# Per-tensor completion semaphores for the graph input loads, and a reordered first load

A Trainium2 kernel in raw Bass, reviewed for correctness before it was run.

## The reference

~~~python
import numpy as np
import jax
import jax.numpy as jnp
def _softmax(x, axis=-1):
    return jax.nn.softmax(x, axis=axis)
def _gelu(x):
    return jax.nn.gelu(x, approximate=True)
def _silu(x):
    return jax.nn.silu(x)
def _sigmoid(x):
    return jax.nn.sigmoid(x)
def _layernorm(x, axis=-1, eps=1e-05):
    m = jnp.mean(x, axis=axis, keepdims=True)
    v = jnp.var(x, axis=axis, keepdims=True)
    return (x - m) / jnp.sqrt(v + eps)
def _scatter_add(tgt, idx, src, axis=0):
    return tgt.at[idx].add(src)
def _segment_sum(src, seg, n):
    return jax.ops.segment_sum(src, seg, n)
kernel_name = 'mk_adj_resnorm_d4_adj_r2_8dc669'
def setup_inputs(seed: int=0):
    np.random.seed(seed)
    _w = jnp.asarray
    def _rec_inputs():
        import jax
        import jax.numpy as jnp
        _gk = jax.random.key(seed)
        x = -0.0003929 + 0.9999 * jax.random.normal(jax.random.fold_in(_gk, 1), (32, 256, 256), jnp.float32)
        _a = jax.random.bernoulli(jax.random.fold_in(_gk, 2), 0.0625, (32, 256, 256))
        _a = jnp.logical_or(_a, jnp.eye(256, dtype=bool))
        _af = _a.astype(jnp.float32)
        _af = _af * jax.random.uniform(jax.random.fold_in(_gk, 3), (32, 256, 256), jnp.float32, 0.05, 1)
        adj = _af
        _nm = jnp.ones((32, 256), dtype=bool)
        nodemask = _nm
        return (x, adj, nodemask)
    x, adj, nodemask = _rec_inputs()
    def _L0_gnn_setup():
        import jax, jax.numpy as jnp
        import numpy as np
        EPS = 1e-06
        key = jax.random.key(seed)
        k1, k2, k3 = jax.random.split(key, 3)
        B, N, F, O = (8, 2048, 256, 256)
        x = jax.random.normal(k1, (B, N, F), dtype=jnp.float32)
        adj = jax.random.uniform(k2, (B, N, N), dtype=jnp.float32)
        W = jax.random.normal(k3, (O, 2 * F), dtype=jnp.float32) * (1.0 / np.sqrt(2 * F))
        return {'x': x, 'adj': adj, 'W': W}
    _L0_gnn_all = _L0_gnn_setup()
    _L0_gnn_in = {k: v for k, v in _L0_gnn_all.items() if k in ('W',)}
    del _L0_gnn_all
    def _L1_gnn_setup():
        import jax, jax.numpy as jnp
        import numpy as np
        B, N, F_IN, F_HID, F_OUT = (32, 512, 256, 256, 256)
        def _gcn_layer(x, adj, W, b):
            support = jnp.einsum('bnf,fh->bnh', x, W)
            return jnp.einsum('bnm,bmh->bnh', adj, support) + b
        key = jax.random.key(seed)
        ks = jax.random.split(key, 8)
        def xavier(k, fan_in, fan_out):
            bound = float(np.sqrt(6.0 / (fan_in + fan_out)))
            return jax.random.uniform(k, (fan_in, fan_out), jnp.float32, -bound, bound)
        return {'batch_graph': jax.random.normal(ks[0], (B, N, F_IN), jnp.float32), 'adj': jax.random.uniform(ks[1], (B, N, N), jnp.float32), 'W1': xavier(ks[2], F_IN, F_HID), 'b1': jnp.zeros((F_HID,), jnp.float32), 'W2': xavier(ks[3], F_HID, F_HID), 'b2': jnp.zeros((F_HID,), jnp.float32), 'W3': xavier(ks[4], F_HID, F_OUT), 'b3': jnp.zeros((F_OUT,), jnp.float32)}
    _L1_gnn_all = _L1_gnn_setup()
    _L1_gnn_in = {k: v for k, v in _L1_gnn_all.items() if k in ('W1', 'b1', 'W2', 'b2', 'W3', 'b3')}
    del _L1_gnn_all
    def _L2_gnn_setup():
        import jax, jax.numpy as jnp
        import numpy as np
        HEADS = 8
        DIM_HEAD = 64
        LA = 0.33
        LD = 0.33
        LG = 0.33
        key = jax.random.key(seed)
        ks = jax.random.split(key, 6)
        B, N, D = (4, 512, 256)
        inner = HEADS * DIM_HEAD
        x = jax.random.normal(ks[0], (B, N, D), jnp.float32)
        mask = jax.random.uniform(ks[1], (B, N)) < 0.9
        adjacency_mat = (jax.random.uniform(ks[2], (B, N, N)) < 0.05).astype(jnp.float32)
        distance_mat = jax.random.uniform(ks[3], (B, N, N), jnp.float32) * 5.0
        W_qkv = jax.random.normal(ks[4], (D, inner * 3), jnp.float32) * 0.02
        W_out = jax.random.normal(ks[5], (inner, D), jnp.float32) * 0.02
        b_out = jnp.zeros((D,), jnp.float32)
        return {'x': x, 'mask': mask, 'adjacency_mat': adjacency_mat, 'distance_mat': distance_mat, 'W_qkv': W_qkv, 'W_out': W_out, 'b_out': b_out}
    _L2_gnn_all = _L2_gnn_setup()
    _L2_gnn_in = {k: v for k, v in _L2_gnn_all.items() if k in ('W_qkv', 'W_out', 'b_out')}
    del _L2_gnn_all
    def _L3_gnn_setup():
        import jax, jax.numpy as jnp
        import numpy as np
        IN_DIM = 256
        ATT_DIM = 64
        B, N = (4, 2048)
        key = jax.random.key(seed)
        k1, k2, k3, k4 = jax.random.split(key, 4)
        x = jax.random.normal(k1, (B, N, IN_DIM), dtype=jnp.float32)
        adj_matrix = (jax.random.uniform(k2, (B, N, N)) < 0.05).astype(jnp.float32)
        W_qk = jax.random.normal(k3, (2 * ATT_DIM, IN_DIM), dtype=jnp.float32) / np.sqrt(IN_DIM)
        W_v = jax.random.normal(k4, (IN_DIM, IN_DIM), dtype=jnp.float32) / np.sqrt(IN_DIM)
        return {'x': x, 'adj_matrix': adj_matrix, 'W_qk': W_qk, 'W_v': W_v}
    _L3_gnn_all = _L3_gnn_setup()
    _L3_gnn_in = {k: v for k, v in _L3_gnn_all.items() if k in ('W_qk', 'W_v')}
    del _L3_gnn_all
    return {'x': x, 'adj': adj, 'nodemask': nodemask, 'L0_gnn_W': _L0_gnn_in['W'], 'L1_gnn_W1': _L1_gnn_in['W1'], 'L1_gnn_b1': _L1_gnn_in['b1'], 'L1_gnn_W2': _L1_gnn_in['W2'], 'L1_gnn_b2': _L1_gnn_in['b2'], 'L1_gnn_W3': _L1_gnn_in['W3'], 'L1_gnn_b3': _L1_gnn_in['b3'], 'L2_gnn_W_qkv': _L2_gnn_in['W_qkv'], 'L2_gnn_W_out': _L2_gnn_in['W_out'], 'L2_gnn_b_out': _L2_gnn_in['b_out'], 'L3_gnn_W_qk': _L3_gnn_in['W_qk'], 'L3_gnn_W_v': _L3_gnn_in['W_v']}
def reference(x, adj, nodemask, L0_gnn_W, L1_gnn_W1, L1_gnn_b1, L1_gnn_W2, L1_gnn_b2, L1_gnn_W3, L1_gnn_b3, L2_gnn_W_qkv, L2_gnn_W_out, L2_gnn_b_out, L3_gnn_W_qk, L3_gnn_W_v):
    import jax
    import jax.numpy as jnp
    def _L0_gnn_ref(x, adj, W):
        import jax, jax.numpy as jnp
        import numpy as np
        EPS = 1e-06
        deg = jnp.sum(adj, axis=-1, keepdims=True)
        agg = jnp.einsum('bij,bjf->bif', adj, x) / jnp.maximum(deg, EPS)
        cat = jnp.concatenate([x, agg], axis=2)
        out = jnp.einsum('bnf,of->bno', cat, W)
        return jax.nn.relu(out)
    def _L1_gnn_ref(batch_graph, adj, W1, b1, W2, b2, W3, b3):
        import jax, jax.numpy as jnp
        import numpy as np
        B, N, F_IN, F_HID, F_OUT = (32, 512, 256, 256, 256)
        def _gcn_layer(x, adj, W, b):
            support = jnp.einsum('bnf,fh->bnh', x, W)
            return jnp.einsum('bnm,bmh->bnh', adj, support) + b
        x = jax.nn.relu(_gcn_layer(batch_graph, adj, W1, b1))
        x = jax.nn.relu(_gcn_layer(x, adj, W2, b2))
        out = _gcn_layer(x, adj, W3, b3)
        return out
    def _L2_gnn_ref(x, mask, adjacency_mat, distance_mat, W_qkv, W_out, b_out):
        import jax, jax.numpy as jnp
        import numpy as np
        HEADS = 8
        DIM_HEAD = 64
        LA = 0.33
        LD = 0.33
        LG = 0.33
        B, N, _ = x.shape
        scale = DIM_HEAD ** (-0.5)
        qkv = (x @ W_qkv).reshape(B, N, HEADS, 3, DIM_HEAD)
        q, k, v = (jnp.transpose(qkv[..., i, :], (0, 2, 1, 3)) for i in range(3))
        dots = jnp.einsum('bhid,bhjd->bhij', q, k) * scale
        big = jnp.finfo(dots.dtype).max
        m2 = mask[:, None, :, None] & mask[:, None, None, :]
        dots = jnp.where(m2, dots, -big)
        attn = jax.nn.softmax(dots, axis=-1) * LA
        adj = jnp.where(m2, adjacency_mat[:, None], 0.0)
        dist = jnp.where(m2, distance_mat[:, None], big)
        attn = attn + LG * adj + LD * jnp.exp(-dist)
        out = jnp.einsum('bhij,bhjd->bhid', attn, v)
        out = jnp.transpose(out, (0, 2, 1, 3)).reshape(B, N, HEADS * DIM_HEAD)
        return out @ W_out + b_out
    def _L3_gnn_ref(x, adj_matrix, W_qk, W_v):
        import jax, jax.numpy as jnp
        import numpy as np
        IN_DIM = 256
        ATT_DIM = 64
        B, N = (4, 2048)
        qk = jnp.einsum('bnd,ed->bne', x, W_qk)
        q, k = jnp.split(qk, 2, axis=-1)
        v = jnp.einsum('bnd,ed->bne', x, W_v)
        inv_scale = 1.0 / ATT_DIM ** 0.5
        scores = jnp.einsum('bnd,bmd->bnm', q, k) * inv_scale
        w = jnp.sum(scores * adj_matrix, axis=-1, keepdims=True)
        w = jax.nn.softmax(w, axis=1)
        return w * v
    x = _layernorm(x + _L0_gnn_ref(x, adj, L0_gnn_W), axis=-1)
    x = _layernorm(x + _L1_gnn_ref(x, adj, L1_gnn_W1, L1_gnn_b1, L1_gnn_W2, L1_gnn_b2, L1_gnn_W3, L1_gnn_b3), axis=-1)
    x = _layernorm(x + _L2_gnn_ref(x, nodemask, adj, adj, L2_gnn_W_qkv, L2_gnn_W_out, L2_gnn_b_out), axis=-1)
    x = _layernorm(x + _L3_gnn_ref(x, adj, L3_gnn_W_qk, L3_gnn_W_v), axis=-1)
    return x
_drawn_inputs = setup_inputs
def setup_inputs(seed=0):
    import zlib
    import numpy as np
    out = dict(_drawn_inputs(seed))
    spreads = {'L1_gnn_b1': (0.0, 0.1),
     'L1_gnn_b2': (0.0, 0.8),
     'L1_gnn_b3': (0.0, 2.0),
     'L2_gnn_b_out': (0.0, 0.8)}
    factors = {'L3_gnn_W_qk': 8.0, 'L3_gnn_W_v': 8.0}
    for name, (base, spread) in spreads.items():
        noise = np.random.default_rng([zlib.crc32(name.encode()), seed]).standard_normal(out[name].shape)
        drawn = base * np.exp(spread * noise) if base else spread * noise
        out[name] = jnp.asarray(drawn.astype(out[name].dtype))
    for name, factor in factors.items():
        out[name] = (out[name] * factor).astype(out[name].dtype)
    return out
~~~

## The kernel before

This version passed the check below.

Parts that the change does not touch are left out, as marked.

~~~python
from contextlib import ExitStack
import numpy as np
import concourse.bass as bass
from concourse import mybir
F32 = mybir.dt.float32
F32R = mybir.dt.float32r
ALU = mybir.AluOpType
ACT = mybir.ActivationFunctionType
AX = mybir.AxisListType
def graph_blocks_kernel(nc, x, adj, nodemask, L0_W, L1_W1, L1_b1, L1_W2, L1_b2, L1_W3, L1_b3,
                        L2_Wqkv, L2_Wout, L2_bout, L3_Wqk, L3_Wv, out):
    G, N, F = x.shape
    P = 128
    NT = N // P
    FT = F // P
    D = 64
    HEADS = L2_Wout.shape[0] // D
    PAIRS = HEADS // 2
    INNER = HEADS * D
    LN_EPS, DEG_EPS = 1e-5, 1e-6
    MIX = 0.33
    QK_SCALE = D ** -0.5
    BIG = 2.0 ** 100
    L3C = 2 * D + F
    assert (N, F, PAIRS, G % 2) == (256, 256, 4, 0)
    by_node = "g (n p) f -> g p n f"
    x_d, adj_d, out_d = (a.rearrange(by_node, p=P) for a in (x, adj, out))
    ctx = ExitStack()
    with ctx:
        def sb(name, shape, dt=F32):
            return ctx.enter_context(nc.sbuf_tensor(name, shape, dt))
        def sem(name):
            return ctx.enter_context(nc.semaphore(name))
        def sems(name, n=2):
            return [sem(f"{name}_{i}") for i in range(n)]
        w0_raw = sb("w0_raw", [P, F // P, 2 * F])
        w123_raw = sb("w123_raw", [P, 3, FT, F])
        work = sb("work", [P, 2, 2 * NT * 2 * N])
        wqkv_raw = work[:, :, 0:3 * INNER]
        wout_raw = sb("wout_raw", [P, PAIRS, F])
        wqk3_raw = sb("wqk3_raw", [P, F])
        wv3_raw = sb("wv3_raw", [P, FT, F])
        b1_col = sb("b1_col", [P, FT])
        b2_col = sb("b2_col", [P, FT])
        b3_row = sb("b3_row", [P, F])
        bout_row = sb("bout_row", [P, F])
        ident = sb("ident", [P, P])
        one = sb("one", [1, 1])
        minus_half = sb("minus_half", [P, NT])
        eps = sb("eps", [P, NT])
        w0 = [sb(f"w0_{s}", [P, FT, 2 * F], F32R) for s in "hl"]
        w123 = [sb(f"w123_{s}", [P, 3, FT, F], F32R) for s in "hl"]
        wqkv = [sb(f"wqkv_{s}", [P, FT, 3, INNER], F32R) for s in "hl"]
        wout = [sb(f"wout_{s}", [P, PAIRS, F], F32R) for s in "hl"]
        w3 = [sb(f"w3_{s}", [P, FT, L3C], F32R) for s in "hl"]
        mask_all_u8 = sb("mask_all_u8", [G, N], nodemask.dtype)
        mask_all = sb("mask_all", [G, N])
        mask_col = sb("mask_col", [P, NT, G])
        big_col = sb("big_col", [P, NT, G])
        mask_row = sb("mask_row", [P, 2, N], nodemask.dtype)
        x_sb = sb("x_sb", [P, 2, NT, F])
        adj_sb = sb("adj_sb", [P, 2, NT, N])
        exp_adj = sb("exp_adj", [P, NT, N])
        adj_junk = sb("adj_junk", [P, NT, N])
        deg = sb("deg", [P, NT])
        rdeg = sb("rdeg", [P, NT])
        extra = sb("extra", [P, 2, NT, N])
        minus_big = sb("minus_big", [P, 2, NT, N])
        adjT = [sb(f"adjT_{s}", [P, 2, NT, N], F32R) for s in "hl"]
        fT = [sb(f"fT_{s}", [P, FT, N], F32R) for s in "hl"]
        sup = [sb(f"sup_{s}", [P, NT, F], F32R) for s in "hl"]
        self_part = sb("self_part", [P, NT, F])
        x1_pre = sb("x1_pre", [P, NT, F])
        x1 = sb("x1", [P, NT, F])
        x1_b3 = sb("x1_b3", [P, NT, F])
        hid = sb("hid", [P, FT, N])
        hidT = [sb(f"hidT_{s}", [P, FT, N], F32R) for s in "hl"]
        x2_pre = sb("x2_pre", [P, NT, F])
        x2 = sb("x2", [P, NT, F])
        x2_bout = sb("x2_bout", [P, 2, NT, F])
        x2T = [sb(f"x2T_{s}", [P, FT, N], F32R) for s in "hl"]
        v_sb = sb("v_sb", [P, NT, INNER])
        qkT = [sb(f"qkT_{s}", [P, 2, 2, N], F32R) for s in "hl"]
# ... lines 84 to 90 left out
        x3 = sb("x3", [P, NT, F])
        x3T = [sb(f"x3T_{s}", [P, FT, N], F32R) for s in "hl"]
        qkv3 = sb("qkv3", [P, NT, L3C])
        k3 = sb("k3", [P, NT, 2, D], F32R)
        gate_junk = sb("gate_junk", [P, NT, 2, D])
        gate = sb("gate", [P, NT])
        gate_max = sb("gate_max", [1, 1])
        gate_shift = sb("gate_shift", [1, 1])
        gate_sum = sb("gate_sum", [1, 1])
        gate_rsum = sb("gate_rsum", [1, 1])
        gate_exp = sb("gate_exp", [1, N])
        gate_prob = sb("gate_prob", [1, N])
        gate_col = sb("gate_col", [P, NT])
        x4_pre = sb("x4_pre", [P, NT, F])
        y_sb = sb("y_sb", [P, 2, NT, F])
        bn = sb("bn", [P, 4, NT, 6])
        mv = sb("mv", [P, 4, NT, 2])
        rstd = sb("rstd", [P, 4, NT])
        psum = ctx.enter_context(nc.psum_tensor("psum", [P, 8, 512], F32))
        XT = 6
        ADJT = 2
        SUP0 = 1
        SELF = 7
        AGG = 2
        X1T = 0
        GCN = 5
        X2T = 6
        VALUES = 2
        Y = 2
        X3T = 4
        PROJ3 = 2
        ADJK = 3
        GATE_ROW = 4
        GATE_COL = 3
        SUP = (1, 6, 2)
        HID = (6, 5)
        QK = (6, 5, 5, 6)
        SCORES = (0, 6, 4, 4)
        PROBT = ((0, 0), (7, 0), (1, 2), (4, 1))
        PV = (3, 7, 0, 1)
        W0T, W3T, MASK = 0, 2, 4
        def bank(n):
            return psum[:, n]
        def bank2(n):
            return psum[:, n:n + 2]
        def halves(ap):
            return ap.rearrange("p (a b) -> p a b", a=2)
        (dma_mask, dma_w0, dma_w123, dma_w3, dma_wqkv, dma_wout, dma_biases) = (
            sem(n) for n in ("dma_mask", "dma_w0", "dma_w123", "dma_w3", "dma_wqkv", "dma_wout", "dma_biases"))
        dma_graph, dma_out = sems("dma_graph"), sems("dma_out")
        pool_const, pool_ident = sem("pool_const"), sem("pool_ident")
        pool_var, pool_rstd = sems("pool_var", 4), sems("pool_rstd", 4)
        (pe_mask, pe_w0, pe_w3, pe_xT, pe_adjT, pe_sup0, pe_self, pe_agg, pe_x1T, pe_gcn, pe_x2T, pe_v,
         pe_qk, pe_scores, pe_probT, pe_pv, pe_y, pe_x3T, pe_proj3, pe_adjk, pe_gate_row, pe_gate_col) = (
            sem(n) for n in ("pe_mask", "pe_w0", "pe_w3", "pe_xT", "pe_adjT", "pe_sup0", "pe_self", "pe_agg",
                             "pe_x1T", "pe_gcn", "pe_x2T", "pe_v", "pe_qk", "pe_scores", "pe_probT", "pe_pv",
                             "pe_y", "pe_x3T", "pe_proj3", "pe_adjk", "pe_gate_row", "pe_gate_col"))
        pe_sup, pe_hid = sems("pe_sup", 3), sems("pe_hid")
        (act_w, act_mask, act_mask_fp, act_xT, act_adjT, act_deg, act_exp_adj, act_minus_big, act_sup0, act_self,
         act_x1T, act_x2T, act_v, act_qk, act_exp, act_probT, act_oT, act_x3T, act_qkv3, act_gate_exp,
         act_gate_col) = (
            sem(n) for n in ("act_w", "act_mask", "act_mask_fp", "act_xT", "act_adjT", "act_deg", "act_exp_adj",
                             "act_minus_big", "act_sup0", "act_self", "act_x1T", "act_x2T", "act_v", "act_qk",
                             "act_exp", "act_probT", "act_oT", "act_x3T", "act_qkv3", "act_gate_exp",
                             "act_gate_col"))
        act_sup, act_hid, act_hid_hi = sems("act_sup", 3), sems("act_hid"), sems("act_hid_hi")
        (dve_w, dve_xT, dve_adjT, dve_deg, dve_rdeg, dve_adj_sum, dve_extra, dve_sup0, dve_agg, dve_x1_pre,
         dve_x1_b3, dve_x1T, dve_x2_pre, dve_x2_bout, dve_x2T, dve_qk, dve_scores, dve_rsum, dve_prob, dve_oT,
         dve_x3_pre, dve_x3T, dve_k3_hi, dve_k3, dve_gate, dve_gate_max, dve_gate_shift, dve_gate_rsum,
         dve_gate_prob, dve_x4_pre, dve_y) = (
            sem(n) for n in ("dve_w", "dve_xT", "dve_adjT", "dve_deg", "dve_rdeg", "dve_adj_sum", "dve_extra",
                             "dve_sup0", "dve_agg", "dve_x1_pre", "dve_x1_b3", "dve_x1T", "dve_x2_pre",
                             "dve_x2_bout", "dve_x2T", "dve_qk", "dve_scores", "dve_rsum", "dve_prob", "dve_oT",
                             "dve_x3_pre", "dve_x3T", "dve_k3_hi", "dve_k3", "dve_gate", "dve_gate_max",
                             "dve_gate_shift", "dve_gate_rsum", "dve_gate_prob", "dve_x4_pre", "dve_y"))
        dve_sup, dve_hid, dve_x = sems("dve_sup", 3), sems("dve_hid"), sems("dve_x", 3)
        dve_bn, dve_mv = sems("dve_bn", 4), sems("dve_mv", 4)
        def once(g):
            return min(g + 1, G)
        def nth(g, p):
            return min(PAIRS * g + p + 1, PAIRS * G)
        def nth2(g, p, i):
            return min(2 * (PAIRS * g + p) + i + 1, 2 * PAIRS * G)
        def live(g):
            return 0 <= g < G
        def loaded(g):
            return 48 * (g // 2 + 1)
        def reuse(eng, semaphore, n):
            if n > 0:
                eng.wait_ge(semaphore, n)
        W0, W_LAST, W1, W2, W3TH, W_QKV, W_OUT = 1, 2, 3, 4, 5, 6, 8
        BIAS_DMAS = 4
        FIRST, LAST = -1, G + 5
        block = ctx.enter_context(nc.Block())
        @block.sync
        def _(sp):
            def load(g):
                b = g % 2
                reuse(sp, dve_x1_pre, once(g - 2))
                reuse(sp, pe_adjT, once(g - 2))
                reuse(sp, dve_adj_sum, once(g - 2))
                reuse(sp, act_deg, once(g - 2))
                reuse(sp, dve_extra, once(g - 2))
                reuse(sp, act_minus_big, once(g - 2))
                sp.dma_start(x_sb[:, b], x_d[bass.ds(g, 1)].rearrange("g p n f -> (g p) n f")) \
                    .then_inc(dma_graph[b], 16)
                sp.dma_start(adj_sb[:, b], adj_d[bass.ds(g, 1)].rearrange("g p n f -> (g p) n f")) \
                    .then_inc(dma_graph[b], 16)
                sp.dma_start(mask_row[:, b], nodemask[bass.ds(g, 1)].broadcast_to([P, N])) \
                    .then_inc(dma_graph[b], 16)
            def store(g):
                b = g % 2
                sp.wait_ge(dve_y, once(g))
                sp.dma_start(out_d[bass.ds(g, 1)].rearrange("g p n f -> (g p) n f"), y_sb[:, b]) \
                    .then_inc(dma_out[b], 16)
            sp.dma_start(mask_all_u8[:, :], nodemask).then_inc(dma_mask, 16)
            load(0)
            sp.dma_start(w0_raw[:, :, :], L0_W.rearrange("(n p) f -> p n f", p=P)).then_inc(dma_w0, 16)
            sp.dma_start(wqk3_raw[:, :], L3_Wqk).then_inc(dma_w3, 16)
            sp.dma_start(wv3_raw[:, :, :], L3_Wv.rearrange("(n p) f -> p n f", p=P)).then_inc(dma_w3, 16)
            for i, w in enumerate((L1_W1, L1_W2, L1_W3)):
                sp.dma_start(w123_raw[:, i], w.rearrange("(k p) h -> p k h", p=P)).then_inc(dma_w123, 16)
            sp.dma_start(b1_col[:, :], L1_b1.rearrange("(k p) -> p k", p=P), allow_slow_non_contiguous=True) \
                .then_inc(dma_biases, 16)
            sp.dma_start(b2_col[:, :], L1_b2.rearrange("(k p) -> p k", p=P), allow_slow_non_contiguous=True) \
                .then_inc(dma_biases, 16)
            sp.dma_start(b3_row[:, :], L1_b3.rearrange("(a f) -> a f", a=1).broadcast_to([P, F])) \
                .then_inc(dma_biases, 16)
            sp.dma_start(bout_row[:, :], L2_bout.rearrange("(a f) -> a f", a=1).broadcast_to([P, F])) \
                .then_inc(dma_biases, 16)
            load(1)
            sp.dma_start(wqkv_raw[:, :, :], L2_Wqkv.rearrange("(k p) h -> p k h", p=P)).then_inc(dma_wqkv, 16)
            sp.dma_start(wout_raw[:, :, :], L2_Wout.rearrange("(k p) h -> p k h", p=P)).then_inc(dma_wout, 16)
            for k in range(2, G + 4):
                if live(k):
                    load(k)
                if live(k - 4):
                    store(k - 4)
            for b in range(2):
                sp.wait_ge(dma_out[b], 16 * (G // 2))
        @block.gpsimd
        def _(pool):
            nc.gpsimd.memset(one[:, :], 1.0)
            nc.gpsimd.memset(eps[:, :], LN_EPS)
            nc.gpsimd.memset(minus_half[:, :], -0.5).then_inc(pool_const, 1)
            nc.gpsimd.memset(ident[:, :], 0.0).then_inc(pool_ident, 1)
            pool.wait_ge(pool_ident, 1)
            nc.gpsimd.affine_select(out=ident[:, :], in_=ident[:, :], compare_op=ALU.not_equal, fill=1.0,
                                    base=0, pattern=[[-1, P]], channel_multiplier=1).then_inc(pool_ident, 1)
            pool.wait_ge(pool_const, 1)
            def norm_rstd(k, g):
                if not live(g):
                    return
                pool.wait_ge(dve_mv[k], once(g))
                nc.gpsimd.tensor_tensor(mv[:, k, :, 1], mv[:, k, :, 1], eps[:, :], ALU.add) \
                    .then_inc(pool_var[k], 1)
                pool.wait_ge(pool_var[k], once(g))
                nc.gpsimd.tensor_tensor(rstd[:, k], mv[:, k, :, 1], minus_half[:, :], ALU.pow) \
                    .then_inc(pool_rstd[k], 1)
            def slot(s):
                norm_rstd(3, s - 3)
                norm_rstd(0, s)
                norm_rstd(1, s)
                norm_rstd(2, s - 1)
            for s in range(FIRST, LAST):
                slot(s)
        @block.scalar
        def _(act):
            def copy(dst, src, scale=1.0):
                return nc.scalar.activation(dst, src, ACT.Copy, scale=scale)
            def weight_hi(dst, src):
                return copy(dst, src).then_inc(act_w, 1)
            def masks():
                act.wait_ge(dma_mask, 16)
                copy(mask_all[:, :], mask_all_u8[:, :]).then_inc(act_mask_fp, 1)
                act.wait_ge(pe_mask, 1)
                copy(mask_col[:, :, :], bank(MASK)[:, 0:NT * G].rearrange("p (t g) -> p t g", t=NT))
                copy(big_col[:, :, :], bank(MASK)[:, 0:NT * G].rearrange("p (t g) -> p t g", t=NT), scale=BIG) \
                    .then_inc(act_mask, 1)
            def x_hi(g):
                if not live(g):
                    return
                act.wait_ge(pe_xT, once(g))
                copy(fT[0][:, :, :], halves(bank(XT))).then_inc(act_xT, 1)
                if g == 0:
                    act.wait_ge(pe_w0, 1)
                    weight_hi(w0[0][:, :, :], bank2(W0T))
                    act.wait_ge(pe_w3, 1)
                    copy(w3[0][:, 0], bank(W3T)[:, 0:L3C])
                    weight_hi(w3[0][:, 1], bank(W3T + 1)[:, 0:L3C])
            def adj_hi(g):
                if not live(g):
                    return
                act.wait_ge(pe_adjT, once(g))
                reuse(act, pe_adjk, once(g - 2))
                copy(adjT[0][:, g % 2], halves(bank(ADJT))).then_inc(act_adjT, 1)
            def degrees(g):
                if not live(g):
                    return
                act.wait_ge(dma_graph[g % 2], loaded(g))
                for t in range(NT):
                    last = nc.scalar.activation(adj_junk[:, t], adj_sb[:, g % 2, t], ACT.Copy,
                                                accum_out=deg[:, t:t + 1])
                last.then_inc(act_deg, 1)
            def adj_exp(g):
                if not live(g):
                    return
                act.wait_ge(dma_graph[g % 2], loaded(g))
                nc.scalar.activation(exp_adj[:, :, :], adj_sb[:, g % 2], ACT.Exp, scale=-1.0) \
                    .then_inc(act_exp_adj, 1)
            def mask_bias(g):
                if not live(g):
                    return
                act.wait_ge(dma_graph[g % 2], loaded(g))
                if g == 0:
                    act.wait_ge(act_mask, 1)
                for t in range(NT):
                    last = nc.scalar.activation(minus_big[:, g % 2, t], mask_row[:, g % 2], ACT.Copy,
                                                bias=-BIG, scale=big_col[:, t, g:g + 1])
                last.then_inc(act_minus_big, 1)
            def sup0_hi(g):
                if not live(g):
                    return
                act.wait_ge(pe_sup0, once(g))
                copy(sup[0][:, :, :], halves(bank(SUP0))).then_inc(act_sup0, 1)
                if g == 0:
                    act.wait_ge(dma_w123, 16 * 3)
                    for i in range(3):
                        weight_hi(w123[0][:, i], w123_raw[:, i])
            def self_copy(g):
                if not live(g):
                    return
                act.wait_ge(pe_self, once(g))
                copy(self_part[:, :, :], halves(bank(SELF))).then_inc(act_self, 1)
            def x1_hi(g):
                if not live(g):
                    return
                act.wait_ge(pe_x1T, once(g))
                copy(fT[0][:, :, :], halves(bank(X1T))).then_inc(act_x1T, 1)
                if g == 0:
                    act.wait_ge(dma_wqkv, 16)
                    for k in range(FT):
                        weight_hi(wqkv[0][:, k].rearrange("p i (h d) -> p i h d", d=D),
                                  wqkv_raw[:, k].rearrange("p (h i d) -> p i h d", i=3, d=D))
            def sup_hi(layer, g):
                if not live(g):
                    return
                act.wait_ge(pe_sup[layer], once(g))
                copy(sup[0][:, :, :], halves(bank(SUP[layer]))).then_inc(act_sup[layer], 1)
                if g == 0 and layer == 0:
                    act.wait_ge(dma_wout, 16)
                    weight_hi(wout[0][:, :, :], wout_raw[:, :, :])
            def hidden(layer, g):
                if not live(g):
                    return
                if g == 0 and layer == 0:
                    act.wait_ge(dma_biases, 16 * BIAS_DMAS)
                act.wait_ge(pe_hid[layer], once(g))
                for h in range(FT):
                    last = nc.scalar.activation(hid[:, h], bank(HID[layer])[:, h * N:(h + 1) * N], ACT.Relu,
                                                bias=(b1_col, b2_col)[layer][:, h:h + 1])
# ... lines 352 to 462 left out
        def _(dve):
            V_ = nc.vector
            def f32(ap):
                return ap.bitcast(F32)
            def lo(dst, src, hi_part):
                return V_.tensor_tensor(dst, src, f32(hi_part), ALU.subtract)
            def weight_lo(dst, src, hi_part, number, last=True):
                dve.wait_ge(act_w, number)
                step = lo(dst, src, hi_part)
                if last:
                    step.then_inc(dve_w, 1)
            def wqkv_lo(k):
                for i in range(3):
                    weight_lo(wqkv[1][:, k, i].rearrange("p (h d) -> p h d", d=D),
                              wqkv_raw[:, k].rearrange("p (h i d) -> p i h d", i=3, d=D)[:, i],
                              wqkv[0][:, k, i].rearrange("p (h d) -> p h d", d=D), W_QKV + k, last=i == 2)
            def norm_sums(k, src):
                for t in range(NT):
                    last = V_.bn_stats(out=bn[:, k, t], in_=src[:, t])
                last.then_inc(dve_bn[k], 1)
            def norm_stats(k, g):
# ... lines 484 to 504 left out
            def norm_apply(k, g):
                if not live(g):
                    return
                dve.wait_ge(pool_rstd[k], once(g))
                if k == 2:
                    reuse(dve, dve_x4_pre, once(g - 1))
                src, dst = ((x1_pre, x1), (x2_pre, x2), (x3_pre, x3), (x4_pre, y_sb[:, g % 2]))[k]
                if k == 3:
                    reuse(dve, dma_out[g % 2], 16 * (g // 2))
                for t in range(NT):
                    last = V_.tensor_scalar(dst[:, t], src[:, t], mv[:, k, t, 0:1], rstd[:, k, t:t + 1],
                                            ALU.subtract, ALU.mult)
                last.then_inc(dve_y if k == 3 else dve_x[k], 1)
            def x_lo(g):
                if not live(g):
                    return
                dve.wait_ge(act_xT, once(g))
                lo(fT[1][:, :, :], halves(bank(XT)), fT[0][:, :, :]).then_inc(dve_xT, 1)
                if g == 0:
                    weight_lo(w0[1][:, :, :], bank2(W0T), w0[0][:, :, :], W0)
                    weight_lo(w3[1][:, 0], bank(W3T)[:, 0:L3C], w3[0][:, 0], W_LAST, last=False)
                    weight_lo(w3[1][:, 1], bank(W3T + 1)[:, 0:L3C], w3[0][:, 1], W_LAST)
            def adj_lo(g):
                if not live(g):
                    return
                dve.wait_ge(act_adjT, once(g))
                reuse(dve, pe_adjk, once(g - 2))
                lo(adjT[1][:, g % 2], halves(bank(ADJT)), adjT[0][:, g % 2]).then_inc(dve_adjT, 1)
            def degrees(g):
                if not live(g):
                    return
                dve.wait_ge(act_deg, once(g))
                V_.tensor_scalar(rdeg[:, :], deg[:, :], DEG_EPS, None, ALU.max).then_inc(dve_deg, 1)
                dve.wait_ge(dve_deg, once(g))
                V_.reciprocal(rdeg[:, :], rdeg[:, :]).then_inc(dve_rdeg, 1)
            def adj_sum(g):
                if not live(g):
                    return
                dve.wait_ge(act_exp_adj, once(g))
                V_.tensor_tensor(exp_adj[:, :, :], exp_adj[:, :, :], adj_sb[:, g % 2], ALU.add) \
                    .then_inc(dve_adj_sum, 1)
            def adj_extra(g):
                if not live(g):
                    return
                if g == 0:
                    dve.wait_ge(act_mask, 1)
                dve.wait_ge(dve_adj_sum, once(g))
                for t in range(NT):
                    last = V_.scalar_tensor_tensor(out=extra[:, g % 2, t], in0=mask_row[:, g % 2],
                                                   scalar=mask_col[:, t, g:g + 1], in1=exp_adj[:, t],
                                                   op0=ALU.mult, op1=ALU.mult)
                last.then_inc(dve_extra, 1)
            def sup0_lo(g):
                if not live(g):
                    return
                dve.wait_ge(act_sup0, once(g))
                lo(sup[1][:, :, :], halves(bank(SUP0)), sup[0][:, :, :]).then_inc(dve_sup0, 1)
                if g == 0:
                    weight_lo(w123[1][:, 0], w123_raw[:, 0], w123[0][:, 0], W1)
            def aggregate(g):
                if not live(g):
                    return
                dve.wait_ge(pe_agg, once(g))
                dve.wait_ge(act_self, once(g))
                for t in range(NT):
                    last = V_.scalar_tensor_tensor(out=x1_pre[:, t], in0=bank(AGG)[:, t * F:(t + 1) * F],
                                                   scalar=rdeg[:, t:t + 1], in1=self_part[:, t],
                                                   op0=ALU.mult, op1=ALU.add)
                last.then_inc(dve_agg, 1)
            def relu_residual(g):
                if not live(g):
                    return
                dve.wait_ge(dve_agg, once(g))
                V_.scalar_tensor_tensor(out=x1_pre[:, :, :], in0=x1_pre[:, :, :], scalar=0.0, in1=x_sb[:, g % 2],
                                        op0=ALU.max, op1=ALU.add).then_inc(dve_x1_pre, 1)
            def bias_sum(dst, src, row):
                return V_.tensor_tensor(dst, src, row[:, :].unsqueeze(1).broadcast_to([P, NT, F]), ALU.add)
            def x1_bias(g):
                if not live(g):
                    return
                if g == 0:
                    dve.wait_ge(dma_biases, 16 * BIAS_DMAS)
                bias_sum(x1_b3[:, :, :], x1[:, :, :], b3_row).then_inc(dve_x1_b3, 1)
            def x2_bias(g):
                if not live(g):
                    return
                bias_sum(x2_bout[:, g % 2], x2[:, :, :], bout_row).then_inc(dve_x2_bout, 1)
            def x1_lo(g):
                if not live(g):
                    return
                dve.wait_ge(act_x1T, once(g))
                lo(fT[1][:, :, :], halves(bank(X1T)), fT[0][:, :, :]).then_inc(dve_x1T, 1)
                if g == 0:
# ... lines 598 to 680 left out
            def tail_gate(g):
# ... lines 682 to 684 left out
                for t in range(NT):
                    last = V_.tensor_tensor_reduce(
                        out=gate_junk[:, t], in0=bank(ADJK)[:, t * P:(t + 1) * P].rearrange("p (a d) -> p a d", a=2),
                        in1=qkv3[:, t, 0:D].unsqueeze(1).broadcast_to([P, 2, D]), scale=QK_SCALE, scalar=0.0,
                        op0=ALU.mult, op1=ALU.add, accum_out=gate[:, t:t + 1])
                last.then_inc(dve_gate, 1)
# ... lines 691 to 783 left out
        def _(pe):
            mm = nc.tensor.matmul
            HI, LO = 0, 1
            ALL = ((0, 0), (0, 1), (1, 0))
            LEFT_LATE = (((0, 0), (0, 1)), ((1, 0),))
            RIGHT_LATE = (((0, 0), (1, 0)), ((0, 1),))
            def product(dst, terms, passes=ALL, opens=True, closes=True):
                steps = [(left[a], right[b]) for left, right in terms for a, b in passes]
                for n, (left, right) in enumerate(steps):
                    last = mm(dst, left, right, start=opens and n == 0, stop=closes and n == len(steps) - 1)
                return last
            def cut(parts, *index):
                return [a[index] for a in parts]
            A = slice(None)
            def block_of(i, size=P):
                return slice(i * size, (i + 1) * size)
            def transpose_tiles(dst, src):
                for r in range(2):
                    for t in range(2):
                        last = nc.tensor.transpose(dst[:, r * N + t * P:r * N + (t + 1) * P],
                                                   src[:, t, block_of(r)], ident[:, :])
                return last
            def nodes_product(dst, left, right, part, late=LEFT_LATE):
                for t in range(NT):
                    last = product(dst[:, t * F:(t + 1) * F],
                                   [(cut(left, A, k, block_of(t)), cut(right, A, k)) for k in range(FT)],
                                   late[part], opens=part == HI and t == 0, closes=part == LO and t == NT - 1)
                return last
            def weights(g, number):
                if g == 0:
                    pe.wait_ge(dve_w, number)
            def mask_columns():
                pe.wait_ge(act_mask_fp, 1)
                for t in range(NT):
                    last = nc.tensor.transpose(bank(MASK)[:, t * G:(t + 1) * G], mask_all[:, block_of(t)],
                                               ident[0:G, 0:G])
                last.then_inc(pe_mask, 1)
            def weight_transposes():
                pe.wait_ge(dma_w0, 16)
                for k in range(FT):
                    for o in range(2):
                        for half in range(FT):
                            last = nc.tensor.transpose(bank(W0T + k)[:, o * F + half * P:o * F + (half + 1) * P],
                                                       w0_raw[:, half, o * F + k * P:o * F + (k + 1) * P],
                                                       ident[:, :])
                last.then_inc(pe_w0, 1)
                pe.wait_ge(dma_w3, 16 * 2)
                for k in range(FT):
                    nc.tensor.transpose(bank(W3T + k)[:, 0:P], wqk3_raw[:, block_of(k)], ident[:, :])
                    for o in range(FT):
                        last = nc.tensor.transpose(bank(W3T + k)[:, P + o * P:P + (o + 1) * P],
                                                   wv3_raw[:, o, block_of(k)], ident[:, :])
                last.then_inc(pe_w3, 1)
            def x_transpose(g):
                if not live(g):
                    return
                pe.wait_ge(dma_graph[g % 2], loaded(g))
                transpose_tiles(bank(XT), x_sb[:, g % 2]).then_inc(pe_xT, 1)
                if g == 0:
                    weight_transposes()
            def adj_transpose(g):
                if not live(g):
                    return
                pe.wait_ge(dma_graph[g % 2], loaded(g))
                reuse(pe, act_qkv3, once(g - 2))
                transpose_tiles(bank(ADJT), adj_sb[:, g % 2]).then_inc(pe_adjT, 1)
            def support0(g, part):
                if not live(g):
                    return
                if part == HI:
                    weights(g, W_LAST)
                    pe.wait_ge(act_xT, once(g))
                else:
                    pe.wait_ge(dve_xT, once(g))
                last = nodes_product(bank(SUP0), fT, [w[:, :, F:2 * F] for w in w0], part)
                if part == LO:
                    last.then_inc(pe_sup0, 1)
            def self_product(g):
                if not live(g):
                    return
                pe.wait_ge(dve_xT, once(g))
                reuse(pe, dve_scores, nth2(g - 1, 1, 1))
                for part in (HI, LO):
                    last = nodes_product(bank(SELF), fT, [w[:, :, 0:F] for w in w0], part)
                last.then_inc(pe_self, 1)
            def aggregate(g, part):
                if not live(g):
                    return
                if part == HI:
                    pe.wait_ge(act_adjT, once(g))
                    pe.wait_ge(dve_adjT, once(g))
                    pe.wait_ge(act_sup0, once(g))
                else:
                    pe.wait_ge(dve_sup0, once(g))
                last = nodes_product(bank(AGG), [a[:, g % 2] for a in adjT], sup, part, RIGHT_LATE)
                if part == LO:
                    last.then_inc(pe_agg, 1)
            def x1_transpose(g):
                if not live(g):
                    return
                pe.wait_ge(dve_x[0], once(g))
                reuse(pe, act_probT, nth2(g - 1, 0, 1))
                transpose_tiles(bank(X1T), x1).then_inc(pe_x1T, 1)
            def support(layer, g, part):
                if not live(g):
                    return
                if part == HI:
                    weights(g, W1 + layer)
                    if layer == 0:
                        pe.wait_ge(act_x1T, once(g))
# ... lines 894 to 938 left out
            def values(g, part):
# ... lines 940 to 948 left out
                for t in range(NT):
                    last = product(bank(VALUES + t), [(cut(x2T, A, k, block_of(t)), cut(wqkv, A, k, 2)) for k in range(FT)],
                                   LEFT_LATE[part], opens=part == HI, closes=part == LO)
                if part == LO:
                    last.then_inc(pe_v, 1)
            def qk(g, p):
# ... lines 955 to 960 left out
                for i in range(2):
                    last = product(bank(QK[p])[:, i * N:(i + 1) * N],
                                   [(cut(wqkv, A, k, i, block_of(p)), cut(x2T, A, k)) for k in range(FT)])
                last.then_inc(pe_qk, 1)
            def scores(g, p):
# ... lines 966 to 1023 left out
            def tail_project(g, part):
# ... lines 1025 to 1030 left out
                for t in range(NT):
                    last = product(bank(PROJ3 + t)[:, 0:L3C],
                                   [(cut(x3T, A, k, block_of(t)), cut(w3, A, k)) for k in range(FT)],
                                   LEFT_LATE[part], opens=part == HI, closes=part == LO)
                if part == LO:
# ... lines 1036 to 1121 left out
_INS = ["x", "adj", "nodemask", "L0_gnn_W", "L1_gnn_W1", "L1_gnn_b1", "L1_gnn_W2", "L1_gnn_b2", "L1_gnn_W3",
        "L1_gnn_b3", "L2_gnn_W_qkv", "L2_gnn_W_out", "L2_gnn_b_out", "L3_gnn_W_qk", "L3_gnn_W_v"]
def kernel(**inputs):
# ... lines 1125 to 1130 left out
    for name in _INS:
        a = _np.ascontiguousarray(inputs[name])
        arrays[f"in_{name}"] = a
        args.append(nc.dram_tensor(f"in_{name}", a.shape, _mybir.dt.from_np(a.dtype), kind="ExternalInput").ap())
    args.append(nc.dram_tensor("out_0", inputs["x"].shape, F32, kind="ExternalOutput").ap())
# ... lines 1136 to 1139 left out
~~~

## The change

Each graph's node features, adjacency and mask row used to signal one shared semaphore pair, so every reader waited for all three transfers. The change gives each tensor its own double-buffered pair (`dma_x`, `dma_adj`, `dma_mask_row`) and makes each reader wait only for the tensor it uses. For graph 0 it issues the features first, then the layer-0 weights, then the adjacency and mask, so that the feature and weight transposes can start earlier. Arithmetic and buffers stay as they were, apart from spelling one shape as `FT`.

~~~diff
--- before.py
+++ after.py
@@ -32,9 +32,9 @@
         def sem(name):
             return ctx.enter_context(nc.semaphore(name))
         def sems(name, n=2):
             return [sem(f"{name}_{i}") for i in range(n)]
-        w0_raw = sb("w0_raw", [P, F // P, 2 * F])
+        w0_raw = sb("w0_raw", [P, FT, 2 * F])
         w123_raw = sb("w123_raw", [P, 3, FT, F])
         work = sb("work", [P, 2, 2 * NT * 2 * N])
         wqkv_raw = work[:, :, 0:3 * INNER]
         wout_raw = sb("wout_raw", [P, PAIRS, F])
@@ -136,9 +136,9 @@
         def halves(ap):
             return ap.rearrange("p (a b) -> p a b", a=2)
         (dma_mask, dma_w0, dma_w123, dma_w3, dma_wqkv, dma_wout, dma_biases) = (
             sem(n) for n in ("dma_mask", "dma_w0", "dma_w123", "dma_w3", "dma_wqkv", "dma_wout", "dma_biases"))
-        dma_graph, dma_out = sems("dma_graph"), sems("dma_out")
+        dma_x, dma_adj, dma_mask_row, dma_out = (sems(n) for n in ("dma_x", "dma_adj", "dma_mask_row", "dma_out"))
         pool_const, pool_ident = sem("pool_const"), sem("pool_ident")
         pool_var, pool_rstd = sems("pool_var", 4), sems("pool_rstd", 4)
         (pe_mask, pe_w0, pe_w3, pe_xT, pe_adjT, pe_sup0, pe_self, pe_agg, pe_x1T, pe_gcn, pe_x2T, pe_v,
          pe_qk, pe_scores, pe_probT, pe_pv, pe_y, pe_x3T, pe_proj3, pe_adjk, pe_gate_row, pe_gate_col) = (
@@ -173,9 +173,9 @@
             return min(2 * (PAIRS * g + p) + i + 1, 2 * PAIRS * G)
         def live(g):
             return 0 <= g < G
         def loaded(g):
-            return 48 * (g // 2 + 1)
+            return 16 * (g // 2 + 1)
         def reuse(eng, semaphore, n):
             if n > 0:
                 eng.wait_ge(semaphore, n)
         W0, W_LAST, W1, W2, W3TH, W_QKV, W_OUT = 1, 2, 3, 4, 5, 6, 8
@@ -183,30 +183,35 @@
         FIRST, LAST = -1, G + 5
         block = ctx.enter_context(nc.Block())
         @block.sync
         def _(sp):
+            def fetch(dst, src, g, semaphore):
+                sp.dma_start(dst[:, g % 2], src[bass.ds(g, 1)].rearrange("g p n f -> (g p) n f")) \
+                    .then_inc(semaphore[g % 2], 16)
+            def load_x(g):
+                fetch(x_sb, x_d, g, dma_x)
+            def load_rest(g):
+                fetch(adj_sb, adj_d, g, dma_adj)
+                sp.dma_start(mask_row[:, g % 2], nodemask[bass.ds(g, 1)].broadcast_to([P, N])) \
+                    .then_inc(dma_mask_row[g % 2], 16)
             def load(g):
-                b = g % 2
                 reuse(sp, dve_x1_pre, once(g - 2))
                 reuse(sp, pe_adjT, once(g - 2))
                 reuse(sp, dve_adj_sum, once(g - 2))
                 reuse(sp, act_deg, once(g - 2))
                 reuse(sp, dve_extra, once(g - 2))
                 reuse(sp, act_minus_big, once(g - 2))
-                sp.dma_start(x_sb[:, b], x_d[bass.ds(g, 1)].rearrange("g p n f -> (g p) n f")) \
-                    .then_inc(dma_graph[b], 16)
-                sp.dma_start(adj_sb[:, b], adj_d[bass.ds(g, 1)].rearrange("g p n f -> (g p) n f")) \
-                    .then_inc(dma_graph[b], 16)
-                sp.dma_start(mask_row[:, b], nodemask[bass.ds(g, 1)].broadcast_to([P, N])) \
-                    .then_inc(dma_graph[b], 16)
+                load_x(g)
+                load_rest(g)
             def store(g):
                 b = g % 2
                 sp.wait_ge(dve_y, once(g))
                 sp.dma_start(out_d[bass.ds(g, 1)].rearrange("g p n f -> (g p) n f"), y_sb[:, b]) \
                     .then_inc(dma_out[b], 16)
             sp.dma_start(mask_all_u8[:, :], nodemask).then_inc(dma_mask, 16)
-            load(0)
+            load_x(0)
             sp.dma_start(w0_raw[:, :, :], L0_W.rearrange("(n p) f -> p n f", p=P)).then_inc(dma_w0, 16)
+            load_rest(0)
             sp.dma_start(wqk3_raw[:, :], L3_Wqk).then_inc(dma_w3, 16)
             sp.dma_start(wv3_raw[:, :, :], L3_Wv.rearrange("(n p) f -> p n f", p=P)).then_inc(dma_w3, 16)
             for i, w in enumerate((L1_W1, L1_W2, L1_W3)):
                 sp.dma_start(w123_raw[:, i], w.rearrange("(k p) h -> p k h", p=P)).then_inc(dma_w123, 16)
@@ -286,23 +291,23 @@
                 copy(adjT[0][:, g % 2], halves(bank(ADJT))).then_inc(act_adjT, 1)
             def degrees(g):
                 if not live(g):
                     return
-                act.wait_ge(dma_graph[g % 2], loaded(g))
+                act.wait_ge(dma_adj[g % 2], loaded(g))
                 for t in range(NT):
                     last = nc.scalar.activation(adj_junk[:, t], adj_sb[:, g % 2, t], ACT.Copy,
                                                 accum_out=deg[:, t:t + 1])
                 last.then_inc(act_deg, 1)
             def adj_exp(g):
                 if not live(g):
                     return
-                act.wait_ge(dma_graph[g % 2], loaded(g))
+                act.wait_ge(dma_adj[g % 2], loaded(g))
                 nc.scalar.activation(exp_adj[:, :, :], adj_sb[:, g % 2], ACT.Exp, scale=-1.0) \
                     .then_inc(act_exp_adj, 1)
             def mask_bias(g):
                 if not live(g):
                     return
-                act.wait_ge(dma_graph[g % 2], loaded(g))
+                act.wait_ge(dma_mask_row[g % 2], loaded(g))
                 if g == 0:
                     act.wait_ge(act_mask, 1)
                 for t in range(NT):
                     last = nc.scalar.activation(minus_big[:, g % 2, t], mask_row[:, g % 2], ACT.Copy,
@@ -547,8 +552,9 @@
                 if not live(g):
                     return
                 if g == 0:
                     dve.wait_ge(act_mask, 1)
+                dve.wait_ge(dma_mask_row[g % 2], loaded(g))
                 dve.wait_ge(dve_adj_sum, once(g))
                 for t in range(NT):
                     last = V_.scalar_tensor_tensor(out=extra[:, g % 2, t], in0=mask_row[:, g % 2],
                                                    scalar=mask_col[:, t, g:g + 1], in1=exp_adj[:, t],
@@ -836,16 +842,16 @@
                 last.then_inc(pe_w3, 1)
             def x_transpose(g):
                 if not live(g):
                     return
-                pe.wait_ge(dma_graph[g % 2], loaded(g))
+                pe.wait_ge(dma_x[g % 2], loaded(g))
                 transpose_tiles(bank(XT), x_sb[:, g % 2]).then_inc(pe_xT, 1)
                 if g == 0:
                     weight_transposes()
             def adj_transpose(g):
                 if not live(g):
                     return
-                pe.wait_ge(dma_graph[g % 2], loaded(g))
+                pe.wait_ge(dma_adj[g % 2], loaded(g))
                 reuse(pe, act_qkv3, once(g - 2))
                 transpose_tiles(bank(ADJT), adj_sb[:, g % 2]).then_inc(pe_adjT, 1)
             def support0(g, part):
                 if not live(g):
~~~

## The check

The check is the build for the chip, then a run in the instruction-level simulator with its race detector on. The run must end, and the outputs must be finite and agree with the reference within bounds. The ways it can end:

A. it passes
B. a data race: two accesses to the same memory (SBUF, PSUM or DRAM) that nothing orders, a PSUM bank conflict among them
C. a semaphore race: a wait that different increments can meet, or an increment or clear that is not ordered with a wait and can change what the wait sees
D. deadlock or hang: instructions wait on each other for ever, whether the build finds the cycle, the simulator stops, or the run times out
E. NaN or inf turns up in an output or on the way
F. wrong values: finite, but they differ from the reference by more than the check allows
G. a read of memory that was never written or still holds another tile's data, or an access out of bounds
H. the build refuses the kernel: no space, an operand or instruction that the hardware rules do not allow, or a check of the builder such as low-precision accumulation
I. the chip stops the program with an error

## The review, before the run

The change removes ordering, so the main question is which accesses relied on the combined count of 48.

**x_sb.** PE reads it in `x_transpose` after `pe.wait_ge(dma_x[g % 2], loaded(g))`. DVE reads it in `relu_residual` with no DMA wait. The chain there is `dve_agg`, then `pe_agg`, whose matmuls use `sup`, built from the transpose of x. It ends at the `dma_x` wait and is closed.

**adj_sb.** ACT `degrees` and `adj_exp`, and PE `adj_transpose`, each wait on `dma_adj`. DVE `adj_sum` reads it after `act_exp_adj`, which ACT raises after its own `dma_adj` wait. Closed.

**mask_row: the place that deserves the least trust.** ACT `mask_bias` now waits on `dma_mask_row`. DVE `adj_extra` used to be covered indirectly, because `act_exp_adj` implied all three transfers. After the split it implies only the adjacency of the two transfers that `adj_extra` depends on, not the mask row. The new `dve.wait_ge(dma_mask_row[g % 2], loaded(g))` restores the missing edge. It sits outside the `if g == 0`, so it runs for every graph.

**Counts.** Each pair member gets one DMA of 16 per use of its slot. `loaded(g)` is now `16 * (g // 2 + 1)`: 16 for g = 0 and 1, 32 for g = 2 and 3, and 256 for g = 30 and 31. With one DMA per step, each threshold means that transfer has fully landed. By the Trainium skill's page on DMA, partial completions of two transfers in flight on one semaphore can fill each other's count. Holding the load of g+2 until every waiter of g has passed rules that out:
- `dma_x`: the PE wait is covered by `dve_x1_pre`, which depends on the transpose.
- `dma_adj`: the ACT waits are covered by `act_deg` and `dve_adj_sum`, and the PE wait by `pe_adjT`.
- `dma_mask_row`: the waits are covered by `act_minus_big` and by `dve_extra`, which follows the new DVE wait.

All six `reuse` waits stay ahead of `load_x(g)` in `load`, so the same conditions guard both the buffer overwrite and the next increment. For g = 0 and 1 `once(g - 2)` is at most 0 and nothing is waited for. Calling `load_x(0)` and `load_rest(0)` directly therefore skips no guard.

**Ordering carried through the DMA waits.** `x_transpose` has no explicit wait before it writes bank 6, and `adj_exp` has none before it rewrites the single `exp_adj`. Their ordering comes from waits passed earlier in engine program order plus whatever the load's semaphore carries from SP. All three DMAs follow the same SP waits, so each separate semaphore carries what the shared one carried. Only completion of the other two input transfers is lost, and the readers above account for it.

**Start-up PSUM.** The weight transposes use banks 0 to 3, the mask bank 4 and x bank 6. `adj_transpose(0)` reuses bank 2 after `W3T`. The old input-DMA wait for graph 0 had no dependency on the ACT and DVE readers of `W3T`, so it cannot have ordered that reuse. Whatever did is unchanged. The same argument covers `ident`.

**Deadlock.** SP issues both initial loads and all weight transfers without a compute wait. For later graphs every reader waits for a subset of what it waited for before, directly or indirectly. The added DVE wait asks for a transfer that it already needed transitively. No cycle appears.

**Build.** The generator yields four lists for four names. `fetch` reproduces the old slices. `FT` equals `F // P`, so `w0_raw` keeps its shape. Named semaphores go from 123 to 127, against the 256 per core that the skill overview states, of which some are reserved. Every input-tensor reader in the shown code has dropped `dma_graph`. The omitted parts cover later attention and gate stages, which have no evident need for it; a leftover name is a small remaining risk.

**Numerics.** No operand, dtype or accumulation flag changes.

Chances: A 94%, B 2%, C 1%, D 1%, E 0.2%, F 0.5%, G 0.3%, H 0.9%, I 0.1%.

Forecast: A.

## The result

The version passed the check. It also gave the right result on a Trainium2 chip.

## Why

The split leaves the buffers and arithmetic alone and redraws the ordering edges from the input loads. It holds because each printed reader still has an edge to the transfer it reads, and each new count has one meaning.

**The DVE read of `mask_row`.** SP fills `mask_row`. `mask_bias` on ACT and `adj_extra` on DVE read it. Before the change DVE had no DMA wait there. It waited on `dve_adj_sum`, which follows `act_exp_adj`, which ACT raised after a wait on the combined count. That count stood for features, adjacency and mask together.

After the split, `adj_exp` waits on `dma_adj` alone, so that wait no longer says anything about the mask. The added `dve.wait_ge(dma_mask_row[g % 2], loaded(g))` restores the edge, outside `if g == 0`, for every graph. `adj_extra` does not wait on `act_minus_big`, so nothing printed carries the wait inside `mask_bias` to DVE; the order of calls on ACT, which might, is in lines left out. Without the added line, no printed edge would order the mask DMA before the DVE read, which would be a data race on SBUF unless an edge in the lines left out ordered the two (not run).

**Counts.** Each member of a pair gets one increment of 16 per graph of its parity, and `loaded(g)` is `16 * (g // 2 + 1)`: 16 for graphs 0 and 1, 32 for 2 and 3. Keeping 48 would hang. The wait for graph 0 would need the third load into that slot, while the second is held by `reuse(sp, pe_adjT, once(g - 2))` and its companions (not run). Keeping one shared semaphore with a threshold of 16 would let increments of any of the three transfers meet the wait (not run).

**Next load against the last wait.** If the load for g+2 is issued after every waiter for g has passed, its increments cannot meet a wait for g.
- `dma_x`: the PE wait precedes the transpose, which leads through `sup` and `dve_agg` to `dve_x1_pre`.
- `dma_adj`: its three waiters are covered by `act_deg`, by `dve_adj_sum` (after `act_exp_adj`) and by `pe_adjT`.
- `dma_mask_row`: its two waiters are covered by `act_minus_big` and `dve_extra`.

All six `reuse` waits stand before `load_x(g)` in `load`. Moving some of them between the two halves could have left a transfer unguarded.

**Reads with no DMA wait of their own.** `relu_residual` reads `x_sb` after `dve_agg`, which rests on matmuls over a support built from the transposed features. `adj_sum` reads `adj_sb` after `act_exp_adj`. Both chains lead back to the semaphore of the tensor read.

**The reordered first load.** `load_x(0)` and `load_rest(0)` bypass the guards in `load`, but for graph 0 `once(g - 2)` is -1 and `reuse` waits only for n > 0. SP issues these transfers without a compute wait, so putting the weights between them cannot block.

**Reuse of single buffers.** `adj_exp` rewrites the only `exp_adj`. Load g+1 waits for `dve_extra` of graph g-1, not g, so that guard by itself does not protect the rewrite from `adj_extra(g)`. Whether another guard of the load or another wait in ACT's order does so depends on the order of calls in lines left out. The change keeps all six guards ahead of every transfer and changes no wait on a compute semaphore.

The simulator pass with the race detector on, and the right result on the chip, agree with this account. They do not say which edges order the banks at start-up, since the order of calls on PE is in lines left out. Nor does any shown run give the time gained.

## On a chip

A simulator pass cannot try every real landing order of the three transfers, and the Trainium skill's page on DMA says that transfers from one issuing engine need not complete in order. The separate completion waits in the code make that order irrelevant for the reads shown, and the version did give the right result on a Trainium2 chip.

## The review in hindsight

The forecast was right. The deciding step was "After the split it implies only the adjacency": the review asked what the old count had meant to an engine that never waited on it, found `adj_extra`, and matched it to the added wait. The list of waiters per semaphore then closed the question of early increments.

One passage leaves a question open. For `exp_adj` the review says the ordering comes from waits passed earlier in program order "plus whatever the load's semaphore carries from SP". The load of graph g+1 waits for `dve_extra` of graph g-1, not g, so that guard by itself does not protect `exp_adj` from `adj_extra(g)`. The conclusion stands, because each new semaphore carries the same SP waits as the old one, but the printed code does not show which wait gives the protection.

## What to carry to other kernels

When one completion semaphore for several transfers is split, list every reader of every buffer, including readers on engines that never waited on it and were covered only through another engine's wait. Check that each such reader still has an edge, direct or through a chain of waits, to the transfer it reads, and add a wait where it has none. Then recompute the thresholds from the increments per slot, and check that the next load is held until the earlier one on its semaphore is known to have landed, for example until every waiter on each new semaphore has passed, because partial completions of two transfers in flight can fill one count.
